# Attention score tiles: how the score matmuls, the exponentials and their semaphores divide each step into two halves

A Trainium2 kernel in raw Bass, reviewed for correctness before it was run.

## The reference

~~~python
import numpy as np
import jax
import jax.numpy as jnp
def _softmax(x, axis=-1):
    return jax.nn.softmax(x, axis=axis)
def _gelu(x):
    return jax.nn.gelu(x, approximate=True)
def _silu(x):
    return jax.nn.silu(x)
def _sigmoid(x):
    return jax.nn.sigmoid(x)
def _layernorm(x, axis=-1, eps=1e-05):
    m = jnp.mean(x, axis=axis, keepdims=True)
    v = jnp.var(x, axis=axis, keepdims=True)
    return (x - m) / jnp.sqrt(v + eps)
def _scatter_add(tgt, idx, src, axis=0):
    return tgt.at[idx].add(src)
def _segment_sum(src, seg, n):
    return jax.ops.segment_sum(src, seg, n)
kernel_name = 'mk_adj_preln_d2_adj_r2_ecfc8c'
def setup_inputs(seed: int=0):
    np.random.seed(seed)
    _w = jnp.asarray
    def _rec_inputs():
        import jax
        import jax.numpy as jnp
        _gk = jax.random.key(seed)
        x = -0.0005146 + 1 * jax.random.normal(jax.random.fold_in(_gk, 1), (8, 1024, 128), jnp.float32)
        _a = jax.random.bernoulli(jax.random.fold_in(_gk, 2), 0.0078125, (8, 1024, 1024))
        adj = _a.astype(jnp.int32)
        return (x, adj)
    x, adj = _rec_inputs()
    def _L0_gnn_setup():
        import jax, jax.numpy as jnp
        import numpy as np
        B, N, C, OUT, S = (4, 1024, 128, 128, 25)
        DENSITY = 0.008
        key = jax.random.key(seed)
        kA, kX, kW = jax.random.split(key, 3)
        A = jax.random.bernoulli(kA, DENSITY, (B, N, N)).astype(jnp.int32)
        X = jax.random.normal(kX, (B, N, C), dtype=jnp.float32)
        W = jax.random.normal(kW, (2 * C, OUT), dtype=jnp.float32) * np.float32(1.0 / np.sqrt(2 * C))
        b = jnp.zeros((OUT,), dtype=jnp.float32)
        return {'A': A, 'X': X, 'W': W, 'b': b}
    _L0_gnn_all = _L0_gnn_setup()
    _L0_gnn_in = {k: v for k, v in _L0_gnn_all.items() if k in ('W', 'b')}
    del _L0_gnn_all
    def _L1_gnn_setup():
        import jax, jax.numpy as jnp
        import numpy as np
        DIM = 128
        HEADS = 8
        HEAD_DIM = DIM // HEADS
        DFF = 4 * DIM
        EPS = 1e-05
        def _layernorm(x, g, b):
            m = jnp.mean(x, axis=-1, keepdims=True)
            v = jnp.mean(jnp.square(x - m), axis=-1, keepdims=True)
            return (x - m) * jax.lax.rsqrt(v + EPS) * g + b
        key = jax.random.key(seed)
        ks = jax.random.split(key, 12)
        B, N = (8, 512)
        s = 1.0 / np.sqrt(DIM)
        x = jax.random.normal(ks[0], (B, N, DIM), dtype=jnp.float32)
        adj = jax.random.randint(ks[1], (B, N, N), 0, 2, dtype=jnp.int32)
        return {'x': x, 'adj': adj, 'Wqkv': jax.random.normal(ks[2], (3 * DIM, DIM), jnp.float32) * s, 'bqkv': jnp.zeros((3 * DIM,), jnp.float32), 'Wo': jax.random.normal(ks[3], (DIM, DIM), jnp.float32) * s, 'bo': jnp.zeros((DIM,), jnp.float32), 'ln1_g': jnp.ones((DIM,), jnp.float32), 'ln1_b': jnp.zeros((DIM,), jnp.float32), 'W1': jax.random.normal(ks[4], (DFF, DIM), jnp.float32) * s, 'b1': jnp.zeros((DFF,), jnp.float32), 'W2': jax.random.normal(ks[5], (DIM, DFF), jnp.float32) * (1.0 / np.sqrt(DFF)), 'b2': jnp.zeros((DIM,), jnp.float32), 'ln2_g': jnp.ones((DIM,), jnp.float32), 'ln2_b': jnp.zeros((DIM,), jnp.float32)}
    _L1_gnn_all = _L1_gnn_setup()
    _L1_gnn_in = {k: v for k, v in _L1_gnn_all.items() if k in ('Wqkv', 'bqkv', 'Wo', 'bo', 'ln1_g', 'ln1_b', 'W1', 'b1', 'W2', 'b2', 'ln2_g', 'ln2_b')}
    del _L1_gnn_all
    return {'x': x, 'adj': adj, 'L0_gnn_W': _L0_gnn_in['W'], 'L0_gnn_b': _L0_gnn_in['b'], 'L1_gnn_Wqkv': _L1_gnn_in['Wqkv'], 'L1_gnn_bqkv': _L1_gnn_in['bqkv'], 'L1_gnn_Wo': _L1_gnn_in['Wo'], 'L1_gnn_bo': _L1_gnn_in['bo'], 'L1_gnn_ln1_g': _L1_gnn_in['ln1_g'], 'L1_gnn_ln1_b': _L1_gnn_in['ln1_b'], 'L1_gnn_W1': _L1_gnn_in['W1'], 'L1_gnn_b1': _L1_gnn_in['b1'], 'L1_gnn_W2': _L1_gnn_in['W2'], 'L1_gnn_b2': _L1_gnn_in['b2'], 'L1_gnn_ln2_g': _L1_gnn_in['ln2_g'], 'L1_gnn_ln2_b': _L1_gnn_in['ln2_b']}
def reference(x, adj, L0_gnn_W, L0_gnn_b, L1_gnn_Wqkv, L1_gnn_bqkv, L1_gnn_Wo, L1_gnn_bo, L1_gnn_ln1_g, L1_gnn_ln1_b, L1_gnn_W1, L1_gnn_b1, L1_gnn_W2, L1_gnn_b2, L1_gnn_ln2_g, L1_gnn_ln2_b):
    import jax
    import jax.numpy as jnp
    def _L0_gnn_ref(A, X, W, b):
        import jax, jax.numpy as jnp
        import numpy as np
        B, N, C, OUT, S = (4, 1024, 128, 128, 25)
        DENSITY = 0.008
        mask = A != 0
        neg_inf = jnp.float32(-jnp.inf)
        pri = -jnp.arange(N, dtype=jnp.float32)
        scores = jnp.where(mask, pri, neg_inf)
        vals, idx = jax.lax.top_k(scores, S)
        valid = vals > neg_inf
        feats = jax.vmap(lambda x, i: x[i])(X, idx)
        feats = jnp.where(valid[..., None], feats, neg_inf)
        agg = feats.max(axis=2)
        degree = mask.sum(axis=-1)
        agg = jnp.where((degree <= S)[..., None], jnp.maximum(agg, 0.0), agg)
        h = jnp.concatenate([X, agg], axis=-1)
        out = jax.nn.relu(jnp.einsum('bnf,fo->bno', h, W) + b)
        return out
    def _L1_gnn_ref(x, adj, Wqkv, bqkv, Wo, bo, ln1_g, ln1_b, W1, b1, W2, b2, ln2_g, ln2_b):
        import jax, jax.numpy as jnp
        import numpy as np
        DIM = 128
        HEADS = 8
        HEAD_DIM = DIM // HEADS
        DFF = 4 * DIM
        EPS = 1e-05
        def _layernorm(x, g, b):
            m = jnp.mean(x, axis=-1, keepdims=True)
            v = jnp.mean(jnp.square(x - m), axis=-1, keepdims=True)
            return (x - m) * jax.lax.rsqrt(v + EPS) * g + b
        B, N, _ = x.shape
        eye = jnp.eye(N, dtype=bool)[None]
        allowed = (adj > 0) | (jnp.swapaxes(adj, 1, 2) > 0) | eye
        qkv = x @ Wqkv.T + bqkv
        q, k, v = jnp.split(qkv, 3, axis=-1)
        def heads(t):
            return t.reshape(B, N, HEADS, HEAD_DIM).transpose(0, 2, 1, 3)
        q, k, v = (heads(q), heads(k), heads(v))
        scale = 1.0 / np.sqrt(HEAD_DIM)
        scores = jnp.einsum('bhqd,bhkd->bhqk', q * scale, k)
        scores = jnp.where(allowed[:, None], scores, -jnp.inf)
        attn = jax.nn.softmax(scores, axis=-1)
        ctx = jnp.einsum('bhqk,bhkd->bhqd', attn, v)
        ctx = ctx.transpose(0, 2, 1, 3).reshape(B, N, DIM)
        attn_out = ctx @ Wo.T + bo
        x = _layernorm(x + attn_out, ln1_g, ln1_b)
        ff = jax.nn.relu(x @ W1.T + b1) @ W2.T + b2
        x = _layernorm(x + ff, ln2_g, ln2_b)
        return x
    h = jnp.maximum(_layernorm(x, axis=-1), 0.0)
    x = x + _L0_gnn_ref(adj, h, L0_gnn_W, L0_gnn_b)
    h = jnp.maximum(_layernorm(x, axis=-1), 0.0)
    x = x + _L1_gnn_ref(h, adj, L1_gnn_Wqkv, L1_gnn_bqkv, L1_gnn_Wo, L1_gnn_bo, L1_gnn_ln1_g, L1_gnn_ln1_b, L1_gnn_W1, L1_gnn_b1, L1_gnn_W2, L1_gnn_b2, L1_gnn_ln2_g, L1_gnn_ln2_b)
    return x
_drawn_inputs = setup_inputs
def setup_inputs(seed=0):
    import zlib
    import numpy as np
    out = dict(_drawn_inputs(seed))
    spreads = {'L0_gnn_b': (0.0, 0.1),
     'L1_gnn_bqkv': (0.0, 0.1),
     'L1_gnn_bo': (0.0, 0.1),
     'L1_gnn_ln1_g': (1.0, 0.2),
     'L1_gnn_ln1_b': (0.0, 0.1),
     'L1_gnn_b1': (0.0, 0.298),
     'L1_gnn_b2': (0.0, 0.1),
     'L1_gnn_ln2_g': (1.0, 0.2),
     'L1_gnn_ln2_b': (0.0, 0.1)}
    factors = {}
    for name, (base, spread) in spreads.items():
        noise = np.random.default_rng([zlib.crc32(name.encode()), seed]).standard_normal(out[name].shape)
        drawn = base * np.exp(spread * noise) if base else spread * noise
        out[name] = jnp.asarray(drawn.astype(out[name].dtype))
    for name, factor in factors.items():
        out[name] = (out[name] * factor).astype(out[name].dtype)
    return out
~~~

## The kernel before

This version passed the check below.

Parts that the change does not touch are left out, as marked.

~~~python
import concourse.bass as bass
from concourse import mybir
from contextlib import ExitStack
fp32 = mybir.dt.float32
bf16 = mybir.dt.bfloat16
fp16 = mybir.dt.float16
i32 = mybir.dt.int32
ALU = mybir.AluOpType
ACT = mybir.ActivationFunctionType
AX = mybir.AxisListType
B, N, C = 8, 1024, 128
P = 128
T = N // P
HALF = N // 2
TH = T // 2
S = 25
LW = 32
DEST, COUNT = 25, 26
HEADS, D = 8, 16
DFF = 4 * C
FC = DFF // P
EPS = 1e-5
SCALE = 1.0 / D ** 0.5
MASKED = -float(2 ** 100)
GROUP = 4
SPAN = P // GROUP
VW = D + 1
UNITS = 4
STEPS = UNITS * T
SAFE = 60.0 / SCALE
CHUNKS = 8
CW = N // CHUNKS
MAGIC = float(0x5F3759DF)
NA = 13
BASE = [16, 11, 10, 9, 8, 7, 6, 5]
CUTS = [[18, 20, S], [12, S], [11, S], [10, S], [9, S], [8, S], [7, S], [6, S]]
L0B, BO, B12, BV = range(4)
G2, B2R = range(2)
PROJECTIONS = [(0, 0, 0), (1, 0, 0), (1, 0, 1), (0, 1, 0), (1, 1, 0), (1, 1, 1), (0, 0, 1), (0, 1, 1)]
FAR_AT = {0: [(0, 0), (1, 1)], 1: [(2, 0)], 2: [(3, 1), (4, 0)], 4: [(5, 1)], 5: [(6, 2)], 6: [(7, 2)]}
NEAR_AT = {17: [(0, 2), (1, 0)], 20: [(2, 2)], 21: [(3, 2)], 23: [(4, 2)], 24: [(5, 2), (6, 0)], 25: [(7, 2)]}
HID_AT = {9: [(0, 0), (1, 1)], 10: [(2, 0), (3, 1)], 13: [(4, 1), (5, 2)], 14: [(6, 1), (7, 2)]}
FFN_AT = {11: (0, 0), 12: (0, 1), 15: (1, 0), 16: (1, 1)}
PROJ_AT = {27: [(0, 0), (1, 1)], 28: [(2, 2), (3, 0)], 29: [(4, 1), (5, 2)], 30: [(6, 0), (7, 1)]}
MASK_AT = {7: 0, 9: 1, 11: 2, 13: 3, 15: 4, 17: 5, 19: 6, 21: 7}
AGGS = 4
class Chain:
    def __init__(self, eng, sem):
        self.eng, self.sem, self.n = eng, sem, 0
    def step(self, ins):
        ins.then_inc(self.sem, 1)
        self.n += 1
    def settle(self):
        self.eng.wait_ge(self.sem, self.n)
    def link(self, ins):
        self.step(ins)
        self.settle()
def program(nc, x, adj, L0_W, L0_b, Wqkv, bqkv, Wo, bo, ln1_g, ln1_b, W1, b1, W2, b2, ln2_g, ln2_b, out):
    h_rows = nc.dram_tensor("h_rows", [B * (N + 1), C], fp32).ap()
    lists = [nc.dram_tensor("neighbour_lists%d" % k, [N, LW], i32).ap() for k in range(2)]
    pooled = [nc.dram_tensor("pooled_rows%d" % k, [N, C], fp32).ap() for k in range(2)]
    ctx = ExitStack()
    with ctx:
        def sb(name, shape, dt=fp32):
            return ctx.enter_context(nc.sbuf_tensor(name, shape, dt))
        def sem(name):
            return ctx.enter_context(nc.semaphore(name))
        identf = sb("identf", [P, P])
        identb = sb("identb", [P, P], bf16)
        negident = sb("negident", [P, P], bf16)
        before = sb("before", [P, P], bf16)
        onesb = sb("onesb", [P, P], bf16)
        head_sum = sb("head_sum", [P, GROUP])
        zero_rows = sb("zero_rows", [B, C])
        prio = sb("prio", [P, N], fp16)
# ... lines 76 to 127 left out
        y2 = h2T[:, :].rearrange("p (t c) -> p t c", t=T)
        q_near = sb("q_near", [P, 2, HALF])
        q_far = sb("q_far", [P, 2, 2, HALF])
        k_g0 = sb("k_g0", [P, N])
        k_g1 = sb("k_g1", [P, 2, N])
        va_g0 = sb("va_g0", [P, T, GROUP, VW])
        va_g1 = sb("va_g1", [P, 2, T, GROUP, VW])
        m1 = sb("m1", [P, T, N], bf16)
        barred = sb("barred", [P, T, N], bf16)
        probs = sb("probs", [P, 2, GROUP, HALF])
        ctx_raw = sb("ctx_raw", [P, HALF])
        rden = sb("rden", [P, TH, GROUP])
        ctxn = sb("ctxn", [P, T, C])
        amax = sb("amax", [P, 2, 2, 2])
# ... lines 142 to 146 left out
        shf = sb("shf", [HEADS * TH, P])
        wstage = probs[:, :, :, :].rearrange("p j a n -> p (j a n)")
        stage_w1 = wstage[:, 2048:2560]
        stage_rows = wstage[:, 2560:3072].rearrange("p (j c) -> p j c", j=4)
        stage_b2 = wstage[:, 3072:3200]
        stage_part = wstage[:, 3200:3712].bitcast(bf16).rearrange("p (k j c) -> p k j c", k=2, j=4)
        sc = ctx.enter_context(nc.psum_tensor("sc", [P, 4, HALF], fp32))
        cb = ctx.enter_context(nc.psum_tensor("cb", [P, HALF], fp32))
        m = ctx.enter_context(nc.psum_tensor("m", [P, 3, HALF], fp32))
# ... lines 156 to 212 left out
        s_near_ready = sem("near_ready")
        s_scores = sem("scores")
        s_probs = sem("probs")
        s_pv = sem("pv")
        s_ctx_sb = sem("ctx_sb")
# ... lines 218 to 233 left out
        ADJ = [s_adj_in0, s_adj_in1]
        W_LOADS = 16 * (1 + 3 + 1 + FC + 1 + 2 + 5 + 2 * 2 * GROUP + FC + 2)
# ... lines 236 to 243 left out
        def keys_of(g, f, kt):
            cols = slice(kt * P, (kt + 1) * P)
            return k_g1[:, f % 2, cols] if g else k_g0[:, cols]
        def queries_of(g, f, qh):
            return q_far[:, f % 2, g, :] if qh else q_near[:, g, :]
        def projected(j, f):
# ... lines 250 to 263 left out
        with nc.Block() as block:
            @block.sync
            def _(sp):
                def load_weights():
# ... lines 268 to 280 left out
                    for a in range(2):
                        for g in range(2):
                            for h in range(GROUP):
                                at = a * C + (g * GROUP + h) * D
                                sp.dma_start(bqk[h * SPAN:h * SPAN + D, a, g:g + 1], bqkv[at:at + D].rearrange("(p a) -> p a", a=1)).then_inc(s_w_in, 16)
                    for j in range(FC):
                        sp.dma_start(b1c[:, j:j + 1], b1[j * C:(j + 1) * C].rearrange("(p a) -> p a", a=1)).then_inc(s_w_in, 16)
# ... lines 288 to 295 left out
                def load_mask_tile(f, t):
# ... lines 297 to 299 left out
                    sp.dma_start(adj_m[:, :], adj[f, t * P:(t + 1) * P, :]).then_inc(s_mask_in, 16)
                def load_shift(g, qh):
                    sp.wait_ge(s_nflag, g + 1)
                    wide = sp.value_load(nflag_i[0:1, g % 2:g % 2 + 1], min_val=0, max_val=1)
                    with sp.If(wide > 0):
                        sp.wait_ge(s_gshift, 4 * g + 2 * qh + 2)
                        for h in range(HEADS):
                            q = queries_of(h // GROUP, g, qh)
                            at = h % GROUP * SPAN + D
                            sp.dma_start(q[at:at + 1, :], shf[h * TH:(h + 1) * TH, :]).then_inc(s_shift_in, 16)
                    with sp.Else():
                        sp.sem_inc(s_shift_in, 16 * HEADS)
# ... lines 312 to 464 left out
            def _(dve):
# ... lines 466 to 537 left out
                def crowded_tiles(r):
# ... lines 539 to 542 left out
                    with dve.If(again > 0):
                        for t in range(T):
                            key = keys[:, t, :]
                            for k in range(4):
                                v = vals[:, t, 8 * k:8 * k + 8]
                                at = 8 * T * r + 8 * t + 2 * k
                                nc.vector.max(v, key).then_inc(s_crowded, 1)
                                dve.wait_ge(s_crowded, at + 1)
                                nc.vector.match_replace(out=key, in_to_replace=v, in_values=key, imm_value=0.0).then_inc(s_crowded, 1)
                                dve.wait_ge(s_crowded, at + 2)
                    with dve.Else():
                        dve.sem_inc(s_crowded, 8 * T)
# ... lines 555 to 575 left out
                def pool_tile(f, t):
# ... lines 577 to 587 left out
                    def further(level):
                        lo, hi = BASE[t], CUTS[t][level]
                        at = ch.n
                        if level + 1 < len(CUTS[t]):
# ... lines 592 to 594 left out
                            with dve.Else():
# ... lines 596 to 598 left out
                                if many > ch.n - at:
                                    dve.sem_inc(s_chain, many - (ch.n - at))
                            ch.n = at + many
                        else:
                            dve.wait_ge(s_more[f][t], 16 * (hi - lo))
# ... lines 604 to 607 left out
                    for v in rest:
                        fold(v)
                    at = ch.n
                    with dve.If(n > BASE[t]):
                        further(0)
                    with dve.Else():
                        dve.sem_inc(s_chain, ch.n - at)
                    ch.settle()
                    dve.sem_inc(s_pooled, 1)
                def context(g, u):
                    qh, hg = divmod(u, 2)
                    dve.wait_ge(s_ctx_rows, UNITS * g + u + 1)
                    c = m[:, 2, :].rearrange("p (t g d) -> p t g d", t=TH, g=GROUP)
                    ch.link(nc.vector.reciprocal(rden[:, :, :], c[:, :, :, D]))
                    rd = rden[:, :, :].rearrange("p t (g a) -> p t g a", a=1).to_broadcast([P, TH, GROUP, D])
                    o = ctxn[:, qh * TH:(qh + 1) * TH, hg * GROUP * D:(hg + 1) * GROUP * D].rearrange("p t (g d) -> p t g d", d=D)
                    nc.vector.tensor_tensor(o, c[:, :, :, 0:D], rd, ALU.mult).then_inc(s_ctxn, 1)
                def residual(p):
                    for h in range(2):
                        dve.wait_ge(s_proj_ready, 2 * p + h + 1)
                        k = slice(h * TH, (h + 1) * TH)
                        nc.vector.scalar_tensor_tensor(out=y[:, k, :], in0=h2[:, p % 2, k, :], scalar=0.0,
                                                       in1=m[:, h, :].rearrange("p (t c) -> p t c", t=TH), op0=ALU.max, op1=ALU.add).then_inc(s_y_ready, 1)
# ... lines 631 to 635 left out
                def finish(p, h):
                    tiles = (h * TH, (h + 1) * TH)
                    k = slice(*tiles)
                    def ffn(t):
                        return m[:, h, t % TH * C:(t % TH + 1) * C]
# ... lines 641 to 652 left out
                def linear(f):
# ... lines 654 to 662 left out
                    for h in range(2):
                        for t in range(h * TH, (h + 1) * TH):
                            last = nc.vector.tensor_scalar(h2[:, f % 2, t, :], x1[:, f % 2, t, :], nw2[:, 4, t:t + 1], nw2[:, 3, t:t + 1], ALU.mult, ALU.add)
                        last.then_inc(s_h2_ready, 1)
                def largest(f):
                    def amax_of(j, a, g, v):
                        ch.step(nc.vector.tensor_reduce(amax[:, a, g, j:j + 1], v, AX.X, ALU.max, apply_absolute_value=True))
                    dve.wait_ge(s_qk_sb, 8 * f + 3)
                    amax_of(0, 0, 0, q_near[:, 0, :])
                    amax_of(0, 1, 0, k_g0[:, 0:HALF])
                    amax_of(1, 1, 0, k_g0[:, HALF:N])
                    dve.wait_ge(s_qk_sb, 8 * f + 6)
                    amax_of(0, 0, 1, q_near[:, 1, :])
                    amax_of(0, 1, 1, k_g1[:, f % 2, 0:HALF])
                    amax_of(1, 1, 1, k_g1[:, f % 2, HALF:N])
                def largest_rest(f):
                    def amax_of(j, a, g, v):
                        ch.step(nc.vector.tensor_reduce(amax[:, a, g, j:j + 1], v, AX.X, ALU.max, apply_absolute_value=True))
                    dve.wait_ge(s_qk_sb, 8 * f + 8)
                    amax_of(1, 0, 0, q_far[:, f % 2, 0, :])
# ... lines 683 to 688 left out
                    nc.vector.tensor_scalar(nflag_i[0:1, f % 2:f % 2 + 1], nflag[0:1, :], SAFE, None, ALU.is_gt).then_inc(s_nflag, 1)
                def wide_maxima(g, qh):
                    dve.wait_ge(s_nflag, g + 1)
                    wide = dve.value_load(nflag_i[0:1, g % 2:g % 2 + 1], min_val=0, max_val=1)
                    count = HEADS * TH
                    at = (2 * g + qh) * count
                    with dve.If(wide > 0):
                        for i in range(count):
                            dve.wait_ge(s_gscores, at + i + 1)
                            nc.vector.tensor_reduce(shift[:, i:i + 1], sc[:, 2 * (i % 2):2 * (i % 2) + 2, :].rearrange("p a n -> p (a n)"),
                                                    AX.X, ALU.max).then_inc(s_gmax, 1)
                        dve.wait_ge(s_gmax, at + count)
                        nc.vector.tensor_scalar(shift[:, :], shift[:, :], -1.0, None, ALU.mult).then_inc(s_gshift, 1)
                        dve.wait_ge(s_gshift_row, 2 * g + qh + 1)
                        nc.vector.tensor_copy(shf[:, :], sc[0:count, 0, 0:P]).then_inc(s_gshift, 1)
                    with dve.Else():
                        dve.sem_inc(s_gmax, count)
# ... lines 706 to 759 left out
                        list_tile(l, 4)
                    if live(r):
                        pool_tile(r, 1)
                    if live(g):
                        context(g, 2)
                    if live(l):
                        list_tile(l, 5)
                        merge_pair(4)
                    if live(f):
                        largest(f)
                    if live(l):
                        list_tile(l, 6)
                    if live(r):
                        pool_tile(r, 2)
                    if live(f):
                        largest_rest(f)
                    if live(l):
                        list_tile(l, 7)
                        merge_pair(6)
            @block.scalar
            def _(act):
                def setup():
                    act.wait_ge(s_setup, 3)
                    for a in range(2):
                        act.wait_ge(s_wT_ready, 1)
                        nc.scalar.activation(wqk[:, a, :, :].rearrange("p g (h w) -> p (g h) w", h=GROUP)[:, :, 0:D],
                                             sc[:, 0, a * C:(a + 1) * C].rearrange("p (h d) -> p h d", d=D), ACT.Copy)
                    nc.scalar.activation(wv[:, :], sc[:, 0, 2 * C:3 * C], ACT.Copy)
                    nc.scalar.activation(woT[:, :], sc[:, 0, 3 * C:4 * C], ACT.Copy).then_inc(s_wT_sb, 1)
                    act.wait_ge(s_wT_ready, 2)
                    nc.scalar.activation(stage_w1, sc[:, 1, :], ACT.Copy)
                    nc.scalar.activation(w1T[:, :], sc[:, 1, :], ACT.Copy, scale=g1c[:, 0:1]).then_inc(s_wT_sb, 1)
                    act.wait_ge(s_wT_ready, 3)
                    nc.scalar.activation(w2T[:, :, :], sc[:, 2, :].rearrange("p (c o) -> p c o", c=FC), ACT.Copy).then_inc(s_wT_sb, 1)
                def half_out(dst, bank, ready, n, done, func=ACT.Copy):
                    act.wait_ge(ready, n)
                    nc.scalar.activation(dst, m[:, bank, :], func).then_inc(done, 1)
                def halves_out(dst, g, ready, done, func=ACT.Copy):
                    for h in range(2):
                        half_out(dst[:, h * HALF:(h + 1) * HALF], h, ready, 2 * g + h + 1, done, func)
                def bar(g, kt, bank, half, counts, done):
                    act.wait_ge(counts, T * g + kt + 1)
                    nc.scalar.activation(barred[:, kt, half * HALF:(half + 1) * HALF], m[:, bank, :], ACT.Relu, bias=1.0, scale=-1.0).then_inc(done, 1)
                def exps(g, n):
                    i = STEPS * g + n
                    for pair in range(2):
                        act.wait_ge(s_scores, 2 * i + pair + 1)
                        if i >= 2 and pair == 0:
                            act.wait_ge(s_pv, i - 1)
                        nc.scalar.activation(probs[:, i % 2, 2 * pair:2 * pair + 2, :], sc[:, 2 * pair:2 * pair + 2, :], ACT.Exp, scale=SCALE).then_inc(s_probs, 1)
                def context_out(g, u):
                    act.wait_ge(s_pv, STEPS * g + T * (u + 1))
                    if UNITS * g + u:
                        act.wait_ge(s_ctx_rows, UNITS * g + u)
                    nc.scalar.activation(ctx_raw[:, :], cb[:, :], ACT.Copy).then_inc(s_ctx_sb, 1)
                def mask_tile(f, t):
                    act.wait_ge(s_mask_in, 16 * (T * f + t + 1))
                    nc.scalar.activation(m1[:, t, :], adj_m[:, :], ACT.Relu).then_inc(s_m1_ready, 1)
                def first_norm(l, t):
                    if t == 0:
                        act.wait_ge(s_rstd1, l + 1)
                    nc.scalar.activation(xh[:, t, :], xh[:, t, :], ACT.Relu, bias=nw1[:, 3, t:t + 1], scale=nw1[:, 4, t:t + 1]).then_inc(s_h_ready, 1)
                def hidden(p, c, bank):
                    half, k = divmod(c, FC)
                    act.wait_ge(s_hid_ready, 2 * FC * p + c + 1)
                    if half and k == 0:
                        act.wait_ge(s_ffn_ready, 2 * p + 1)
                    nc.scalar.activation(hid[:, k, :], m[:, bank, :], ACT.Relu, bias=b1c[:, k:k + 1]).then_inc(s_hid_sb, 1)
                def projection(f, j, bank):
                    a, hg, _h = PROJECTIONS[j]
                    act.wait_ge(s_qk_ready, 8 * f + j + 1)
                    nc.scalar.activation(projected(j, f), m[:, bank, :], ACT.Identity, bias=bqk[:, a, hg:hg + 1]).then_inc(s_qk_sb, 1)
                def value_rows(f, h):
                    act.wait_ge(s_v_ready, 2 * f + h + 1)
                    if f and h == 0:
                        act.wait_ge(s_pv, STEPS * f - T)
                    v = m[:, h, :].rearrange("p (t g d) -> p t g d", t=TH, d=D)
                    for hg in range(2):
                        ins = nc.scalar.activation(values_of(hg, f)[:, h * TH:(h + 1) * TH, :, 0:D], v[:, :, hg * GROUP:(hg + 1) * GROUP, :], ACT.Copy)
                    ins.then_inc(s_v_sb, 1)
                setup()
                for s in range(-3, B + 1):
                    g, p, f, r, l = s, s - 1, s + 1, s + 2, s + 3
                    for n in range(STEPS):
                        if live(g):
                            exps(g, n)
                        if n == 0 and live(p):
                            context_out(p, 3)
                        if n in (8, 16, 24) and live(g):
                            context_out(g, n // T - 1)
                        if live(g):
                            for kt, bank in FAR_AT.get(n, ()):
                                bar(g, kt, bank, 1, s_far_counts, s_far_ready)
                        if n == 3 and live(p):
                            halves_out(turned, p, s_ctxT_ready, s_ctxT_sb)
                        if n == 8 and live(p):
                            halves_out(turned, p, s_nT_ready, s_nT_sb)
                        if live(p):
                            for c, bank in HID_AT.get(n, ()):
                                hidden(p, c, bank)
                        if live(f) and n in MASK_AT:
                            mask_tile(f, MASK_AT[n])
                        if live(l) and n in (22, 23):
                            for t in range((n - 22) * TH, (n - 21) * TH):
                                first_norm(l, t)
                        if live(f):
                            if n in (18, 19):
                                h = n - 18
                                half_out(hT[:, h * HALF:(h + 1) * HALF], 0, s_hT_ready, 2 * f + h + 1, s_hT_sb)
                            for kt, bank in NEAR_AT.get(n, ()):
                                bar(f, kt, bank, 0, s_near_counts, s_near_ready)
                            if n == 20:
                                halves_out(aT, f, s_aT_ready, s_aT_sb)
                            if n == 25:
                                if p >= 0:
                                    act.wait_ge(s_out_stored, 32 * (p + 1))
                                halves_out(h2T, f, s_h2T_ready, s_h2T_sb, ACT.Relu)
                            if n == 26:
                                value_rows(f, 0)
                                value_rows(f, 1)
                            for j, bank in PROJ_AT.get(n, ()):
                                projection(f, j, bank)
            @block.tensor
            def _(pe):
                freed = [None, None, None]
# ... lines 885 to 887 left out
                def bias_rows(bank, j):
                    nc.tensor.matmul(m[:, bank, :], onesb[:, :], bias_t[:, j:j + 1, :].to_broadcast([P, TH, C]), start=True, stop=False)
                def transposes(bank, src, done):
                    refill(bank)
                    for t in range(TH):
                        last = nc.tensor.transpose(m[:, bank, t * C:(t + 1) * C], src[:, t, :], identf[:, :])
                    last.then_inc(done, 1)
                def setup():
                    pe.wait_ge(s_w_in, W_LOADS)
                    pe.wait_ge(s_setup, 3)
                    for g in range(3):
                        for j in range(4):
                            k = 4 * g + j
                            last = nc.tensor.transpose(sc[:, g, j * C:(j + 1) * C], wstage[:, k * C:(k + 1) * C], identf[:, :])
                        last.then_inc(s_wT_ready, 1)
                    pe.wait_ge(s_wT_sb, 3)
                    for c in range(FC):
                        last = nc.tensor.matmul(m[:, 0, c:c + 1], stage_w1[:, c * P:(c + 1) * P], g1c[:, 1:2], start=True, stop=True)
                    last.then_inc(s_b1_ready, 1)
                    freed[0] = (s_bias_ready, 1)
                def count_edges(f, kt, bank, half, counts):
                    pe.wait_ge(s_m1_ready, T * f + (T if half else max(kt + 1, TH)))
                    refill(bank)
                    o = m[:, bank, :]
                    nc.tensor.matmul(o, identb[:, :], m1[:, kt, half * HALF:(half + 1) * HALF], start=True, stop=False)
                    if kt // TH == half:
                        a = kt % TH * P
                        nc.tensor.matmul(o[:, a:a + P], identb[:, :], identb[:, :], start=False, stop=False)
                    for j in range(TH):
                        last = nc.tensor.matmul(o[:, j * P:(j + 1) * P], m1[:, half * TH + j, kt * P:(kt + 1) * P], identb[:, :],
                                                start=False, stop=(j == TH - 1))
                    last.then_inc(counts, 1)
                def rank_counts(r):
                    pe.wait_ge(s_rank_in, r + 1)
                    refill(2)
                    for t in range(T):
                        o = m[:, 2, t * COUNT:(t + 1) * COUNT]
                        nc.tensor.matmul(o, onesb[:, :], abovesum[:, :], start=True, stop=False)
                        for e in range(t):
                            nc.tensor.matmul(o, onesb[:, :], onehot[:, e, :], start=False, stop=False)
                        last = nc.tensor.matmul(o, before[:, :], onehot[:, t, :], start=False, stop=True)
                    last.then_inc(s_rank_counts, 1)
                    freed[2] = (s_ranks, 2 * (r + 1))
                def wide_scores(g, qh):
                    i0 = STEPS * g + 2 * T * qh
                    if i0:
                        pe.wait_ge(s_probs, 2 * i0)
                    pe.wait_ge(s_nflag, g + 1)
                    wide = pe.value_load(nflag_i[0:1, g % 2:g % 2 + 1], min_val=0, max_val=1)
                    count = HEADS * TH
                    at = (2 * g + qh) * count
                    with pe.If(wide > 0):
                        pe.wait_ge(s_far_ready if qh else s_near_ready, T * (g + 1))
                        for i in range(count):
                            h, tq = divmod(i, TH)
                            a = h % GROUP * SPAN
                            q = queries_of(h // GROUP, g, qh)
                            if i >= 2:
                                pe.wait_ge(s_gmax, at + i - 1)
                            for kt in range(T):
                                o = sc[:, 2 * (i % 2) + kt // TH, kt % TH * P:(kt % TH + 1) * P]
                                nc.tensor.matmul(o, q[a:a + SPAN, tq * P:(tq + 1) * P], keys_of(h // GROUP, g, kt)[a:a + SPAN, :], start=True, stop=False)
                                cols = slice(qh * HALF + tq * P, qh * HALF + (tq + 1) * P)
                                last = nc.tensor.matmul(o, barred[:, kt, cols], negident[:, :], start=False, stop=True)
                            last.then_inc(s_gscores, 1)
                        pe.wait_ge(s_gshift, 4 * g + 2 * qh + 1)
                        nc.tensor.transpose(sc[0:count, 0, 0:P], shift[:, :], identf[:, :]).then_inc(s_gshift_row, 1)
                        pe.wait_ge(s_shift_in, 16 * HEADS * (2 * g + qh + 1))
                    with pe.Else():
                        pe.sem_inc(s_gscores, count)
                        pe.sem_inc(s_gshift_row, 1)
                def scores(g, n):
                    i = STEPS * g + n
                    u, kt = divmod(n, T)
                    qh, hg = divmod(u, 2)
                    if i:
                        pe.wait_ge(s_probs, 2 * i)
                    if n == 0:
                        pe.wait_ge(s_qk_sb, 8 * (g + 1))
                    if u == 0:
                        pe.wait_ge(s_near_ready, T * g + kt + 1)
                    if u == 2:
                        pe.wait_ge(s_far_ready, T * g + kt + 1)
                    k, q = keys_of(hg, g, kt), queries_of(hg, g, qh)
                    for a in range(GROUP):
                        part = slice(a * SPAN, (a + 1) * SPAN)
                        nc.tensor.matmul(sc[:, a, :], k[part, :], q[part, :], start=True, stop=False)
                    for a in range(GROUP):
                        last = nc.tensor.matmul(sc[:, a, :], negident[:, :], barred[:, kt, qh * HALF:(qh + 1) * HALF], start=False, stop=True)
                        if a % 2:
                            last.then_inc(s_scores, 1)
                def contexts(i):
                    g, n = divmod(i, STEPS)
                    u, kt = divmod(n, T)
                    pe.wait_ge(s_probs, 2 * i + 2)
                    if i == 0:
                        pe.wait_ge(s_setup_dve, 1)
                    if n == 0:
                        pe.wait_ge(s_v_sb, 2 * g + 2)
                    if kt == 0 and UNITS * g + u:
                        pe.wait_ge(s_ctx_sb, UNITS * g + u)
                    for a in range(GROUP):
                        last = nc.tensor.matmul(cb[a * SPAN:a * SPAN + VW, :], values_of(u % 2, g)[:, kt, a, :], probs[:, i % 2, a, :],
                                                start=(kt == 0), stop=(kt == T - 1))
                    last.then_inc(s_pv, 1)
                def context_rows(g, u):
                    pe.wait_ge(s_ctx_sb, UNITS * g + u + 1)
                    refill(2)
                    for t in range(TH):
                        last = nc.tensor.transpose(m[:, 2, t * P:(t + 1) * P], ctx_raw[:, t * P:(t + 1) * P], identf[:, :])
                    last.then_inc(s_ctx_rows, 1)
                    freed[2] = (s_ctxn, UNITS * g + u + 1)
                def project(p, h):
                    refill(h)
                    bias_rows(h, BO)
                    pe.wait_ge(s_ctxT_sb, 2 * p + h + 1)
                    for t in range(TH):
                        cols = slice((h * TH + t) * P, (h * TH + t + 1) * P)
                        last = nc.tensor.matmul(m[:, h, t * C:(t + 1) * C], turned[:, cols], woT[:, :], start=False, stop=(t == TH - 1))
                    last.then_inc(s_proj_ready, 1)
                    freed[h] = (s_y_ready, 2 * p + h + 1)
                def hidden(p, c, bank):
                    half, k = divmod(c, FC)
                    pe.wait_ge(s_nT_sb, 2 * p + half + 1)
                    refill(bank)
                    nc.tensor.matmul(m[:, bank, :], w1T[:, k * P:(k + 1) * P], turned[:, half * HALF:(half + 1) * HALF], start=True, stop=True).then_inc(s_hid_ready, 1)
                    freed[bank] = (s_hid_sb, 2 * FC * p + c + 1)
                def forward(p, half, part):
                    if part == 0:
                        refill(half)
                        bias_rows(half, B12)
                    pe.wait_ge(s_hid_sb, 2 * FC * p + (half + 1) * FC)
                    for t in range(2 * part, 2 * part + 2):
                        o = m[:, half, t * C:(t + 1) * C]
                        cols = slice((half * TH + t) * P, (half * TH + t + 1) * P)
                        nc.tensor.matmul(o, turned[:, cols], diag1[:, :], start=False, stop=False)
                        for k in range(FC):
                            last = nc.tensor.matmul(o, hid[:, k, t * P:(t + 1) * P], w2T[:, k, :], start=False, stop=(t == TH - 1 and k == FC - 1))
                    if part:
                        last.then_inc(s_ffn_ready, 1)
                    freed[half] = (s_ffn_used, T * p + (half + 1) * TH)
                def linear(f, h):
# ... lines 1030 to 1033 left out
                    for t in range(TH):
                        cols = slice((h * TH + t) * P, (h * TH + t + 1) * P)
                        o = m[:, h, t * C:(t + 1) * C]
                        nc.tensor.matmul(o, hT[:, cols], w_l0[:, 0, :], start=False, stop=False)
                        last = nc.tensor.matmul(o, aT[:, cols], w_l0[:, 1, :], start=False, stop=(t == TH - 1))
                    last.then_inc(s_lin_ready, 1)
                    freed[h] = (s_lin_used, 2 * f + h + 1)
                def value_rows(f):
                    for h in range(2):
# ... lines 1043 to 1045 left out
                        for t in range(TH):
                            cols = slice((h * TH + t) * P, (h * TH + t + 1) * P)
                            last = nc.tensor.matmul(m[:, h, t * C:(t + 1) * C], h2T[:, cols], wv[:, :], start=False, stop=(t == TH - 1))
                        last.then_inc(s_v_ready, 1)
                        freed[h] = (s_v_sb, 2 * f + h + 1)
                def projection(f, j, bank):
                    a, hg, h = PROJECTIONS[j]
                    refill(bank)
                    nc.tensor.matmul(m[:, bank, :], wqk[:, a, hg, :], h2T[:, h * HALF:(h + 1) * HALF], start=True, stop=True).then_inc(s_qk_ready, 1)
                    freed[bank] = (s_qk_sb, 8 * f + j + 1)
                setup()
                for s in range(-3, B + 1):
                    g, p, f, r, l = s, s - 1, s + 1, s + 2, s + 3
                    for n in range(STEPS):
# ... lines 1060 to 1066 left out
                        if live(g):
                            for kt, bank in FAR_AT.get(n, ()):
                                count_edges(g, kt, bank, 1, s_far_counts)
                                freed[bank] = (s_far_ready, T * g + kt + 1)
                        if n == 1 and live(p):
                            context_rows(p, 3)
                        if n in (10, 18, 26) and live(g):
                            context_rows(g, n // T - 1)
                        if live(p):
# ... lines 1076 to 1091 left out
                        if live(r):
                            if n == 3:
                                pe.wait_ge(s_full_ready, r + 1)
                                refill(2)
                                nc.tensor.transpose(m[0:1, 2, 0:P], full[:, 0:1], identf[:, :]).then_inc(s_full_rows, 1)
                                freed[2] = (s_rank_in, r + 1)
                            if n == 7:
                                rank_counts(r)
                        if live(f):
# ... lines 1101 to 1124 left out
                            if n == 31:
                                pe.wait_ge(s_prod_ready, f + 1)
                                refill(2)
                                for hg in range(2):
                                    last = nc.tensor.matmul(m[0:1, 2, hg * GROUP:(hg + 1) * GROUP], prod[:, hg:hg + 1], head_sum[:, :], start=True, stop=True)
                                last.then_inc(s_flag_row, 1)
                                freed[2] = (s_nflag, f + 1)
_INS = ['x', 'adj', 'L0_gnn_W', 'L0_gnn_b', 'L1_gnn_Wqkv', 'L1_gnn_bqkv', 'L1_gnn_Wo', 'L1_gnn_bo', 'L1_gnn_ln1_g', 'L1_gnn_ln1_b',
        'L1_gnn_W1', 'L1_gnn_b1', 'L1_gnn_W2', 'L1_gnn_b2', 'L1_gnn_ln2_g', 'L1_gnn_ln2_b']
_OUTS = [((B, N, C), 'float32')]
def kernel(**inputs):
# ... lines 1136 to 1138 left out
    from concourse.bass_utils import run_bass_kernel_spmd as _run
    nc = _bacc.Bacc("TRN2", target_bir_lowering=False, num_devices=1)
    arrays, args = {}, []
    for name in _INS:
        a = _np.ascontiguousarray(inputs[name])
        arrays[f"in_{name}_dram"] = a
        args.append(nc.dram_tensor(f"in_{name}_dram", a.shape, _mybir.dt.from_np(a.dtype), kind="ExternalInput").ap())
    for i, (shape, dtype) in enumerate(_OUTS):
        dt = _mybir.dt.from_np(_np.dtype(dtype))
        args.append(nc.dram_tensor(f"out_{i}_dram", shape, dt, kind="ExternalOutput").ap())
# ... lines 1149 to 1152 left out
~~~

## The change

Each attention step used to hand its scores to ScalarE in two pairs of heads, and TensorE could not begin the next step until both exponentials were done. The change divides the step by query columns instead: each half holds 256 of the 512 columns for all four heads. TensorE may then refill the first column half of `sc` as soon as that half has been exponentiated, while ScalarE works on the other half. The aim is finer overlap of score matmuls and exponentials without more PSUM.

~~~diff
--- before.py
+++ after.py
@@ -12,8 +12,9 @@
 P = 128
 T = N // P
 HALF = N // 2
 TH = T // 2
+QUART = N // 4
 S = 25
 LW = 32
 DEST, COUNT = 25, 26
 HEADS, D = 8, 16
@@ -801,13 +802,14 @@
                     act.wait_ge(counts, T * g + kt + 1)
                     nc.scalar.activation(barred[:, kt, half * HALF:(half + 1) * HALF], m[:, bank, :], ACT.Relu, bias=1.0, scale=-1.0).then_inc(done, 1)
                 def exps(g, n):
                     i = STEPS * g + n
-                    for pair in range(2):
-                        act.wait_ge(s_scores, 2 * i + pair + 1)
-                        if i >= 2 and pair == 0:
+                    for j in range(2):
+                        act.wait_ge(s_scores, 2 * i + j + 1)
+                        if i >= 2 and j == 0:
                             act.wait_ge(s_pv, i - 1)
-                        nc.scalar.activation(probs[:, i % 2, 2 * pair:2 * pair + 2, :], sc[:, 2 * pair:2 * pair + 2, :], ACT.Exp, scale=SCALE).then_inc(s_probs, 1)
+                        cols = slice(j * QUART, (j + 1) * QUART)
+                        nc.scalar.activation(probs[:, i % 2, :, cols], sc[:, :, cols], ACT.Exp, scale=SCALE).then_inc(s_probs, 1)
                 def context_out(g, u):
                     act.wait_ge(s_pv, STEPS * g + T * (u + 1))
                     if UNITS * g + u:
                         act.wait_ge(s_ctx_rows, UNITS * g + u)
@@ -959,24 +961,26 @@
                 def scores(g, n):
                     i = STEPS * g + n
                     u, kt = divmod(n, T)
                     qh, hg = divmod(u, 2)
-                    if i:
-                        pe.wait_ge(s_probs, 2 * i)
                     if n == 0:
                         pe.wait_ge(s_qk_sb, 8 * (g + 1))
                     if u == 0:
                         pe.wait_ge(s_near_ready, T * g + kt + 1)
                     if u == 2:
                         pe.wait_ge(s_far_ready, T * g + kt + 1)
                     k, q = keys_of(hg, g, kt), queries_of(hg, g, qh)
-                    for a in range(GROUP):
-                        part = slice(a * SPAN, (a + 1) * SPAN)
-                        nc.tensor.matmul(sc[:, a, :], k[part, :], q[part, :], start=True, stop=False)
-                    for a in range(GROUP):
-                        last = nc.tensor.matmul(sc[:, a, :], negident[:, :], barred[:, kt, qh * HALF:(qh + 1) * HALF], start=False, stop=True)
-                        if a % 2:
-                            last.then_inc(s_scores, 1)
+                    for j in range(2):
+                        cols = slice(j * QUART, (j + 1) * QUART)
+                        if i:
+                            pe.wait_ge(s_probs, 2 * i - 1 + j)
+                        for a in range(GROUP):
+                            part = slice(a * SPAN, (a + 1) * SPAN)
+                            nc.tensor.matmul(sc[:, a, cols], k[part, :], q[part, cols], start=True, stop=False)
+                        at = qh * HALF + j * QUART
+                        for a in range(GROUP):
+                            last = nc.tensor.matmul(sc[:, a, cols], negident[:, :], barred[:, kt, at:at + QUART], start=False, stop=True)
+                        last.then_inc(s_scores, 1)
                 def contexts(i):
                     g, n = divmod(i, STEPS)
                     u, kt = divmod(n, T)
                     pe.wait_ge(s_probs, 2 * i + 2)
~~~

## The check

The check is the build for the chip, then a run in the instruction-level simulator with its race detector on. The run must end, and the outputs must be finite and agree with the reference within bounds. The ways it can end:

A. it passes
B. a data race: two accesses to the same memory (SBUF, PSUM or DRAM) that nothing orders, a PSUM bank conflict among them
C. a semaphore race: a wait that different increments can meet, or an increment or clear that is not ordered with a wait and can change what the wait sees
D. deadlock or hang: instructions wait on each other for ever, whether the build finds the cycle, the simulator stops, or the run times out
E. NaN or inf turns up in an output or on the way
F. wrong values: finite, but they differ from the reference by more than the check allows
G. a read of memory that was never written or still holds another tile's data, or an access out of bounds
H. the build refuses the kernel: no space, an operand or instruction that the hardware rules do not allow, or a check of the builder such as low-precision accumulation
I. the chip stops the program with an error

## The review, before the run

**Layout of `sc`.** `sc` is `[P, 4, HALF]` in fp32, so each `sc[:, a, :]` is 512 × 4 B = 2 KiB, exactly one PSUM bank. The old split gave ScalarE banks 0–1 and then banks 2–3 (`2 * pair:2 * pair + 2`). The new split `sc[:, :, cols]` takes half the columns of all four banks. Both halves therefore touch the same four banks on all 128 partitions.

**TensorE against ScalarE on `sc` (least trusted).** The byte ranges first. PE at step i, half j waits for `s_probs >= 2 * i - 1 + j`. Half 0 waits for 2i-1, which is exps(i-1, 0). Half 1 waits for 2i, which is exps(i-1, 1). Each column range is thus freed by its own earlier reader, and address by address nothing overlaps.

Banks are a different matter:
- **Step i = 0.** `if i:` skips the wait. After half 0 the last matmul raises `s_scores` to 1, and ACT starts reading `sc[:, :, 0:256]`, banks 0–3. PE goes straight on with j = 1 and writes `sc[:, 0, 256:512]` in bank 0, then banks 1–3. No wait stands between the two.
- **Step i ≥ 1, within the step.** Half 1 needs `s_probs >= 2i`. ACT satisfies this before it begins exps(i, 0), which itself needs `s_scores >= 2i+1`. PE's half 1 writes and ACT's half 0 read are free to run together in all four banks.
- **Across steps.** Half 0 of step i needs only 2i-1. ACT may still be in exps(i-1, 1), reading columns 256:512 of banks 0–3, while PE writes columns 0:256.

The PSUM page of the Trainium skill says a TensorE write and a ScalarE read in one bank and quadrant at one time collide even at disjoint columns. The ACT read covers 4 × 256 = 1024 elements per partition, close to a microsecond, and PE has eight matmuls ready to issue. The overlap is the designed steady state. The old code was safe: within a step the engines held different banks, and `pe.wait_ge(s_probs, 2 * i)` ordered one step against the next.

**Written bits.** Half 1's `start=True` clears the bits of the whole bank, including half 0's columns. Half 0's group already ended with its `negident` matmul (`stop=True`), and clearing bits leaves data alone. The next write to half 0 begins with `start=True` again. Values are safe. `wide_scores` already opens several groups in one bank one after another in the same way.

**Semaphore counts.** `s_scores` still rises by 2 per step, and ACT waits for 2i+1 and 2i+2. `s_probs` still rises by 2, and `contexts` waits for 2i+2, so both halves are present. `wide_scores` waits for 2·i0, the full previous step. Each semaphore has one incrementing engine, in order.

**`probs`.** The slot is `i % 2`. exps waits for `s_pv >= i - 1` before its first half, so contexts(i-2) has finished reading the slot. Half 1 follows on the same engine. Safe.

**Queries, keys, `barred`.** Indices `q[part, cols]` stay within 512, and `at:at + QUART`, with at = qh·512 + j·256, within 1024. ACT rewrites these buffers only after an exps whose `s_scores` wait covers the earlier matmuls. Safe.

**Wide path.** PE waits for `s_shift_in` before the scores, which follows DVE's `shf` copy from `sc`. Safe.

**Deadlock.** The new waits are no stronger than the old ones. PE half 1 needs exps(i-1, 1), whose own waits are only on earlier PE work. No cycle appears.

**Build and numerics.** The matmul output is 256 columns inside one bank. The ACT operands are both `[P, 4, 256]` and fp32. A ScalarE read across banks was already in use. The arithmetic is unchanged.

The only open suspicion is the unordered same-bank access, and no line closes it.

Chances: A 8%, B 84%, C 1%, D 1%, E 1%, F 2%, G 1%, H 1%, I 1%.

Forecast: B.

## The result

The version failed with a data race.

~~~text
PsumBankConflict: PSUM bank conflict (core 0): Activation READ(sc) and the earlier PE WRITE(sc) both use PSUM bank 0, partitions 0-31, and nothing orders them: the earlier instruction is PE instruction #225 and engine Activation is only synchronized with PE instructions through #220. Two engines may not access one 2048-byte PSUM bank within the same 32-partition quadrant at the same time, reads included and whether or not their bytes overlap (here partitions 0-127 on PE and 0-127 on Activation): the bank is one single-ported RAM per partition and the hardware does not arbitrate. On trn2 the NEFF runs to completion and NRT reports TRAINIUM_NC_ERROR_TYPE_PSUM_COLLISION (NRT_EXEC_COMPLETED_WITH_ERR, code 1004), a colliding read can return corrupted data and a colliding Activation or DVE write is mostly dropped; measured for every pairing of a PE write, an Activation read or write and a DVE read or write in one block, clean across quadrants and across banks. Order the two with a semaphore wait, or put them on different banks. (neuron-cc's scheduler fences such pairs, in a pass concourse does not run; Tile serializes the accesses to each PSUM bank.)
Prior Instruction I-20137 :  PE Matmult out=[dt.float32@sc_set+256:[[2048, 128], [1, 256]]] in=[dt.bfloat16@barred_set+256:[[8192, 128], [1, 256]], dt.bfloat16@negident_set:[[128, 128], [1, 128]]] start_tensor_calc=False stop_tensor_calc=True tile_size=(128, 128) tile_position=(0, 0) 
Current Instruction I-17071 : ACT Activation wait:S[scores]>=1 out=[dt.float32@probs_set:[[4096, 128], [512, 4], [1, 256]]] in=[dt.float32@sc_set:[[2048, 128], [512, 4], [1, 256]], 0, 0.25, 0] func=ActivationFunctionType.Exp  update:S[probs]++1
~~~

## Why

`sc` is `[P, 4, HALF]` in fp32, so `sc[:, a, :]` is 512 × 4 B = 2048 B per partition, one PSUM bank. The old code split a step by banks: `sc[:, 2 * pair:2 * pair + 2, :]`. The new code splits by columns: `sc[:, :, cols]`. Each half now touches all four banks on all 128 partitions, so two halves with disjoint bytes still share every bank.

The message fits the first step.
- The Activation waits for `S[scores]>=1`. In `act.wait_ge(s_scores, 2 * i + j + 1)` that value means i = 0, j = 0. It reads columns 0–255 of banks 0–3.
- The PE write goes to `sc_set+256`: head a = 0, column half j = 1, bank 0. It reads `barred_set+256`, which is kt = 0 and `at` = 256. It is the mask matmul, with `start_tensor_calc=False` and `stop_tensor_calc=True`.
- `s_scores` reaches 1 at the last matmul of half 0. If that is #220, then #221–#224 are the four key-query matmuls of half 1, and #225 is the mask matmul for a = 0. This matches "only synchronized with PE instructions through #220" and "#225".

At i = 0, `if i:` skips both waits, so PE goes straight from half 0 to half 1. Later steps have the same gap by the code. `pe.wait_ge(s_probs, 2 * i - 1 + j)` asks for 2i at j = 1, which is met before exps(i, 0) starts. At j = 0 it asks for 2i-1, so this wait does not hold PE back while exps(i-1, 1) may still be reading the same banks. Whether another wait comes first there depends on where the main loop calls `contexts` and `wide_scores`, in lines left out. The waits in `scores` order each byte range against its own earlier reader; they do not order the bank.

No run of a repair is shown. Undoing the whole change gives the version that passed. A smaller change keeps the new waits and returns to bank pairs (not run):

~~~python
# exps, inside its loop over j
nc.scalar.activation(probs[:, i % 2, 2 * j:2 * j + 2, :], sc[:, 2 * j:2 * j + 2, :], ACT.Exp, scale=SCALE).then_inc(s_probs, 1)

# scores
for j in range(2):
    if i:
        pe.wait_ge(s_probs, 2 * i - 1 + j)
    for a in (2 * j, 2 * j + 1):
        part = slice(a * SPAN, (a + 1) * SPAN)
        nc.tensor.matmul(sc[:, a, :], k[part, :], q[part, :], start=True, stop=False)
        last = nc.tensor.matmul(sc[:, a, :], negident[:, :], barred[:, kt, qh * HALF:(qh + 1) * HALF], start=False, stop=True)
    last.then_inc(s_scores, 1)
~~~

By the code, the bank pair in both functions is what removes this conflict. PE then writes banks 0–1 while ACT reads 2–3, or the reverse. The value 2i-1 frees banks 0–1, and 2i frees banks 2–3. It still lets PE refill one half early. The counts stay at two per step, and the waits are no stronger than the old `2 * i`. Removing `QUART` has nothing to do with the fault.

The evidence shows one conflict only. It does not show whether the later overlaps would be reported, what the values would have been, or whether any other fault lies behind this one.

## On a chip

Yes, harm is to be expected wherever the two accesses coincide. The Trainium skill's PSUM page reports that a TensorE write and a ScalarE read in one bank and quadrant raised the collision error even at disjoint columns, that the run then ends with status 1004, and that colliding reads mostly get wrong data. No chip run of this kernel is shown.

## The review in hindsight

The forecast was right, in both letter and place. The deciding step was to translate `sc` into banks before looking at addresses: "exactly one PSUM bank", and then "Both halves therefore touch the same four banks on all 128 partitions." After that, matching waits on the byte ranges could no longer count as safety.

The second step was to try i = 0, where `if i:` drops the waits: "PE goes straight on with j = 1 and writes `sc[:, 0, 256:512]` in bank 0". The tool reports that pair: the read waiting for `S[scores]>=1` and a write to `sc_set+256`.

The overlap within later steps follows from the printed waits. The one across steps also depends on the order of `contexts`, `wide_scores` and `scores` in lines left out, which the review did not mention. The run reported neither. The review gave no repair: it did not say that, by the code, the same early release is possible if the halves are bank pairs.

## What to carry to other kernels

When a change re-cuts a PSUM tile so that one engine fills part of it while another drains the rest, check the cut against bank boundaries: 2 KiB per partition, per 32-partition quadrant. Disjoint columns of one bank do not count as separate memory for two engines, reads included. Check whether the halves lie in different banks, and that waits order the two engines on each bank; where the halves share a bank, check that a wait orders every pair of accesses to it by different engines. Try the first trip too, where guards such as `if i:` remove the waits.
